# A change to a kernel

A Trainium2 kernel in raw Bass. Each change is traced through the code before it is run; then its result is given, and at the end why.

## The inputs

From the reference program:

~~~python
kernel_name = 'mk_vit_tower_d1_tok_img1024_r4_a7ff59'
~~~

The reference program's inputs, by name, type and shape:

~~~text
x: float32 [64, 3, 64, 64]
L0_tok_W1: float32 [768, 256]
L0_tok_b1: float32 [256]
L0_tok_W2: float32 [256, 256]
L0_tok_b2: float32 [256]
L0_attn_B_w: float32 [64, 256]
L0_attn_C_w: float32 [256, 64]
L0_attn_gate_w: float32 [256, 256]
L0_attn_gate_b: float32 [256]
L0_attn_log_decay: float32 [256]
L0_ffn_rW1: float32 [256, 512]
L0_ffn_rb1: float32 [512]
L0_ffn_rW2: float32 [512, 4]
L0_ffn_rb2: float32 [4]
L0_ffn_We1: float32 [4, 256, 1024]
L0_ffn_be1: float32 [4, 1024]
L0_ffn_We2: float32 [4, 1024, 256]
L0_ffn_be2: float32 [4, 256]
~~~

## The kernel

This version passes the check below. Parts that the changes do not touch are left out, as marked.

~~~python
import concourse.bass as bass
from concourse import mybir
TOKENS, D, KP, S, R, E, HID = 1024, 256, 768, 64, 512, 4, 1024
SEQ = 16
P = 128
G = TOKENS // P
HT = TOKENS // 2
DC, KC, RC, HC = D // P, KP // P, R // P, HID // P
TOPK = 2
NT = (TOPK * TOKENS + E * (P - 1)) // P
NTP = NT + 1
EPS = 1e-5
C_IDENT, C_IOTA, C_TRI, C_ONES = 0, 128, 256, 384
# ... lines 14 to 17 left out
C_PAD = C_TOK1 + G
C_ORDER = C_PAD + 1
C_RESET = C_ORDER + E * 2 * E
C_NEGHALF = C_RESET + E * G
C_COLS = C_NEGHALF + G
V_B1, V_GB, V_LD, V_RB1, V_RW2 = 0, DC, 2 * DC, 3 * DC, 3 * DC + RC
V_COLS = V_RW2 + RC * E
def tower(nc, xT, w1, w2, b2, bw, cw, gw, rw1, rb2, we1, be1, we2, be2, vecs, consts, out):
# ... lines 26 to 28 left out
    AX = mybir.AxisListType
    BASE = 16512
    KB = 1024
    def place(name, shape, at, dt=f32):
        return nc.alloc_sbuf_tensor_at(name, [P] + shape, dt, offset=BASE + int(at * KB))
    w1e_hi = place("w1e_hi", [E, DC, HID], 0, f32r)
    w1e_raw = place("w1e_raw", [E, DC, HID], 32)
    w1e_lo = place("w1e_lo", [E, DC, HID], 32, f32r)
    w2e_hi = place("w2e_hi", [E, HC, D], 64, f32r)
    w2e_raw = place("w2e_raw", [E, HC, D], 96)
    w2e_lo = place("w2e_lo", [E, HC, D], 96, f32r)
    x_hi = place("x_hi", [KC, TOKENS], 64, f32r)
    w1_hi = place("w1_hi", [KC, D], 88, f32r)
    x_raw = place("x_raw", [KC, TOKENS], 96)
# ... lines 43 to 58 stand in the diff
    cst = place("cst", [C_COLS], 149)
    vec = place("vec", [V_COLS], 151.75)
    rb2_bc = place("rb2_bc", [E], 151.875)
    decay = place("decay", [DC], 151.90625)
# ... lines 63 to 71 left out
    rw1_hi = place("rw1_hi", [DC, R], 152.75, f32r)
    rw1_raw = place("rw1_raw", [DC, R], 156.75)
    rw1_lo = place("rw1_lo", [DC, R], 156.75, f32r)
    gw_hi = place("gw_hi", [DC, D], 160.75, f32r)
    gw_raw = place("gw_raw", [DC, D], 162.75)
    gw_lo = place("gw_lo", [DC, D], 162.75, f32r)
    w2_hi = place("w2_hi", [DC, D], 164.75, f32r)
    w2_raw = place("w2_raw", [DC, D], 166.75)
    w2_lo = place("w2_lo", [DC, D], 166.75, f32r)
    cw_hi = place("cw_hi", [D], 168.75, f32r)
    cw_raw = place("cw_raw", [D], 169.75)
    cw_lo = place("cw_lo", [D], 169.75, f32r)
    bw_st = place("bw_st", [DC, 2 * S], 170.75, f32r)
    bw_raw = place("bw_raw", [DC, S], 206.75)
    h = place("h", [G, D], 171.75)
    xn = place("xn", [G, D], 179.75)
    h1_hi = place("h1_hi", [DC, TOKENS], 187.75, f32r)
    h1_raw = place("h1_raw", [DC, TOKENS], 195.75)
# ... lines 90 to 109 stand in the diff
    tstart = place("tstart", [E], RT + 2.0625)
    reach = place("reach", [NTP, E - 1], RT + 2.125)
    e_f = place("e_f", [NTP], RT + 2.375)
# ... lines 113 to 118 left out
    hi2 = place("hi2", [2 * G], RT + 3.25)
    lo2 = place("lo2", [2 * G], RT + 3.3125)
    vals = place("vals", [2 * G, 3], RT + 3.375)
# ... lines 122 to 130 stand in the diff
    xg_lo = place("xg_lo", [2, DC, P], 177.75, f32r)
    hpre = place("hpre", [2, HID], 179.75)
    hT_hi = place("hT_hi", [2, HC, P], 187.75, f32r)
    hT_raw = place("hT_raw", [2, HC, P], 195.75)
    hT_lo = place("hT_lo", [2, HC, P], 195.75, f32r)
    xg = place("xg", [2, D], 203.75)
    xn_rows = nc.dram_tensor("xn_rows", [TOKENS, D], f32, kind="Internal").ap()
# ... lines 138 to 145 stand in the diff
    wsm_hi_ok, wsm_ok = sem("wsm_hi_ok"), sem("wsm_ok")
    w1e_hi_ok, w1e_ok = sem("w1e_hi_ok"), sem("w1e_ok")
    w2e_hi_ok, w2e_ok = sem("w2e_hi_ok"), sem("w2e_ok")
# ... lines 149 to 155 stand in the diff
    c_done, attn_ok, attnT_done, h2_ok = sem("c_done"), sem("attn_ok"), sem("attnT_done"), sem("h2_ok")
    router_done, rh_hi_ok, rh_ok = sem("router_done"), sem("rh_hi_ok"), sem("rh_ok")
    rh_used, logitsT_ok, logits_done, rw2_ok = sem("rh_used"), sem("logitsT_ok"), sem("logits_done"), sem("rw2_ok")
    shifted_ok, exp_ok, mask_ok, counts_done = sem("shifted_ok"), sem("exp_ok"), sem("mask_ok"), sem("counts_done")
    onehot_ok, table_done, emap_ok, idx_ok = sem("onehot_ok"), sem("table_done"), sem("emap_ok"), sem("idx_ok")
    xn_stored, h2_stored, zero_ok = sem("xn_stored"), sem("h2_stored"), sem("zero_ok")
# ... lines 162 to 165 left out
    y_ok, yw_ok, scattered = sem("y_ok"), sem("yw_ok"), sem("scattered")
    dve_step = sem("dve_step")
    ident = cst[:, C_IDENT:C_IDENT + P]
    def half(k):
        return slice(k * HT, (k + 1) * HT)
    def rows(g):
# ... lines 172 to 187 stand in the diff
            sp.dma_start(gw_raw[:, :, :], gw.rearrange("(c p) n -> p c n", p=P)).then_inc(mid_in, 16)
            sp.dma_start(rw1_raw[:, :, :], rw1.rearrange("(c p) n -> p c n", p=P)).then_inc(mid_in, 16)
            sp.dma_start(rb2_bc[:, :], rb2.partition_broadcast(P)).then_inc(mid_in, 16)
            for e in range(E):
                sp.dma_start(w1e_raw[:, e], we1[e].rearrange("(c p) n -> p c n", p=P)).then_inc(w1e_in[e], 16)
            sp.dma_start(be2_bc[:, :, :], be2.partition_broadcast(P)).then_inc(be_in, 16)
            sp.wait_ge(embed_done, 2 * DC)
            for e in range(E):
                sp.dma_start(w2e_raw[:, e], we2[e].rearrange("(c p) n -> p c n", p=P)).then_inc(w2e_in[e], 16)
            sp.wait_ge(zero_ok, 1)
            sp.dma_start(out[TOKENS:TOKENS + P, :], zero[:, :]).then_inc(h2_stored, 16)
            for k in range(2):
                gs = slice(4 * k, 4 * k + 4)
                sp.wait_ge(h2_ok, 4 * (k + 1))
                sp.dma_start(out[half(k), :].rearrange("(g p) n -> p g n", p=P), h[:, gs, :]).then_inc(h2_stored, 16)
                sp.wait_ge(xn_v_ok, 4 + 2 * (k + 1))
                sp.wait_ge(xn_a_ok, 4 + 2 * (k + 1))
                sp.dma_start(xn_rows[half(k), :].rearrange("(g p) n -> p g n", p=P), xn[:, gs, :]).then_inc(xn_stored, 16)
            sp.wait_ge(rh_used, 2 * RC)
# ... lines 207 to 213 stand in the diff
                nc.gpsimd.tensor_tensor(rstd[:, 4 * k:4 * k + 4], veps[:, 4 * k:4 * k + 4],
# ... lines 215 to 231 stand in the diff
                w2e_low(e)
            pool.wait_ge(idx_ok, 1)
# ... lines 234 to 258 left out
        @block.scalar
        def _(act):
# ... lines 261 to 293 stand in the diff
                    nc.scalar.activation(xn[:, g, :], h[:, g, :], ACT.Identity, bias=shift[:, g:g + 1],
                                         scale=rstd[:, g:g + 1]).then_inc(xn_a_ok, 1)
            def xT_high(n):
# ... lines 297 to 349 stand in the diff
            def gelu(j, par, first):
                for n in range(2):
# ... lines 352 to 386 left out
        def _(dve):
            steps = [0]
            V = nc.vector
            def then(ins):
                steps[0] += 1
                ins.then_inc(dve_step, 1)
# ... lines 393 to 416 stand in the diff
                for g in gs:
                    last = V.bn_stats(stats[:, g, :], h[:, g, :])
                then(last)
                for g in gs:
                    last = V.bn_aggr(mv[:, g, :], stats[:, g, :])
                then(last)
                V.tensor_scalar(veps[:, 4 * k:4 * k + 4], mv[:, 4 * k:4 * k + 4, 1], EPS, None,
                                ALU.add).then_inc(veps_ok, 1)
                dve.wait_ge(rstd_ok, n + 1)
                V.scalar_tensor_tensor(shift[:, 4 * k:4 * k + 4], mv[:, 4 * k:4 * k + 4, 0], -1.0,
                                       rstd[:, 4 * k:4 * k + 4], ALU.mult, ALU.mult).then_inc(shift_ok, 1)
                for g in gs[0:2]:
                    V.tensor_scalar(xn[:, g, :], h[:, g, :], mv[:, g, 0:1], rstd[:, g:g + 1], ALU.subtract,
                                    ALU.mult).then_inc(xn_v_ok, 1)
            def xT_low(n):
                k = n % 2
# ... lines 433 to 483 stand in the diff
                return steps[0]
            def up(ap, n):
                return ap.unsqueeze(2).broadcast_to([P, ap.shape[1], n])
            def lead(ap, n):
                return ap.unsqueeze(1).broadcast_to([P, n, ap.shape[1]])
# ... lines 489 to 512 stand in the diff
            then(V.tensor_reduce(lsum[:, :], ex[:, :, :], AX.X, ALU.add))
            then(V.reciprocal(lrec[:, :], lsum[:, :]))
            V.tensor_tensor(pr[:, :, :], ex[:, :, :], up(lrec[:, :], E), ALU.mult)
# ... lines 516 to 548 left out
            V.tensor_tensor(oh_hi[:, :, :], up(hi2[:, :], NTP), lead(cst[:, C_IOTA20:C_IOTA20 + NTP], 2 * G),
                            ALU.is_equal)
            for a in range(2):
                V.tensor_copy(vals[:, a * G:(a + 1) * G, 0], cst[:, C_TOK1:C_TOK1 + G])
# ... lines 553 to 570 stand in the diff
            V.tensor_copy(e_of_tile[:, :], e_f[:, :]).then_inc(emap_ok, 1)
            dve.wait_ge(table_done, 1)
            then(V.tensor_copy(tab[:, :, :], bank[0][:, 0:3 * NTP].rearrange("p (k j) -> p k j", k=3)))
            V.tensor_scalar(gather_idx[:, :], tab[:, 0, :], -1.0, 0.0, ALU.add, ALU.max).then_inc(idx_ok, 1)
# ... lines 575 to 626 left out
        def _(pe):
            T = nc.tensor
            def three(dst, st_hi, st_lo, mv_hi, mv_lo, first, last):
# ... lines 630 to 656 stand in the diff
                    for g in range(4 * k, 4 * k + 4):
                        if g % 4 < 2:
                            pe.wait_ge(xn_v_ok, 2 * n + g % 4 + 1)
                        else:
# ... lines 661 to 746 stand in the diff
                    pe.wait_ge(xg_ok, j)
                for c in range(DC):
                    ins = T.transpose(bank[3][:, c * P:(c + 1) * P], xg[:, par, c * P:(c + 1) * P], ident)
                ins.then_inc(xgT_done, 1)
# ... lines 751 to 772 left out
            def down_proj(j, par, first):
# ... lines 774 to 776 left out
                for hc in range(HC):
# ... lines 778 to 781 left out
                    ins = three(bank[par][:, 0:D], hT_hi[:, par, hc, :], hT_lo[:, par, hc, :], w_hi, w_lo,
                                hc == 0, hc == HC - 1)
# ... lines 784 to 797 stand in the diff
                for par in range(2):
                    i = 2 * m + par
# ... lines 800 to 816 left out
    xT = a["x"].reshape(64, 3, gh, 16, gh, 16).transpose(1, 3, 5, 0, 2, 4).reshape(KC, P, TOKENS)
# ... lines 818 to 824 left out
    consts = np.concatenate([
        np.eye(P), one * (p + 1), p[:, None] < p[None, :], np.ones((P, P)), one * (P * np.arange(1, NT + 1)),
        one * np.arange(NTP), one * (P * np.arange(G)), p[:, None] + P * np.arange(G) + 1, p[:, None] + TOKENS + 1,
        one * np.stack([e[None, :] > e[:, None], e[None, :] < e[:, None]], axis=1).reshape(1, -1),
        one * (np.arange(E * G) % G != 0), np.full((P, G), -0.5)], axis=1).astype(np.float32)
# ... lines 830 to 842 left out
~~~

## The check

Each version is built for the chip and then run in the instruction-level simulator with its race detector on. The run must end, and the outputs must be finite and agree with the reference within bounds. A version can fail by a data race, a semaphore race, a deadlock, NaN or inf, wrong values, a read of memory that it has not written, or a refusal by the build. The simulator fills memory that was never written with NaN and refuses most reads of bytes that still belong to an earlier tile. The race detector takes semaphore waits and drains, with what follows from them, as order. Queue order serves between TensorE's matmuls and transposes, except in the row-tile case below; on another engine it does not order a compute instruction's write after an earlier compute instruction's read, whatever the distance. It also counts as data races, when nothing orders them, two engines on one PSUM bank and 32-partition quadrant, reads included; two matmuls from different row tiles of one tiling mode into one bank and quadrant; and two Pool instructions in which different Q7 cores both read or both write the same 16 partitions, the cores being counted from each operand's start partition. A wait on an engine's compute instruction covers its earlier compute instructions. Most reads of SBUF or PSUM bytes last written under another tensor's name are refused, padding included.

## Change 1, to the kernel above

~~~diff
--- before.py
+++ after.py
@@ -43,16 +43,17 @@
     x_lo = place("x_lo", [KC, TOKENS], 96, f32r)
     w1_raw = place("w1_raw", [KC, D], 120)
     w1_lo = place("w1_lo", [KC, D], 120, f32r)
-    scan_out = place("scan_out", [DC, TOKENS], 64)
-    bu_hi = place("bu_hi", [TOKENS], 80, f32r)
-    bu_lo = place("bu_lo", [TOKENS], 84, f32r)
+    bu_hi = place("bu_hi", [TOKENS], 72, f32r)
+    bu_lo = place("bu_lo", [TOKENS], 76, f32r)
+    scan_out = place("scan_out", [DC, TOKENS], 80)
     gate = place("gate", [DC, TOKENS], 88)
+    carry = place("carry", [HT], 142)
+    powers = place("powers", [DC, SEQ], 207.25)
     rh_hi = place("rh_hi", [4, HT], 128, f32r)
     rh_raw = place("rh_raw", [4, HT], 136)
     rh_lo = place("rh_lo", [4, HT], 136, f32r)
     rw2_st = place("rw2_st", [RC, P], 203.75, f32r)
     logitsT = place("logitsT", [TOKENS], 164.75)
-    warm = place("warm", [P + HT], 179.75, mybir.dt.bfloat16)
     be1_bc = place("be1_bc", [E, HID], 128)
     be2_bc = place("be2_bc", [E, D], 144)
     b2_bc = place("b2_bc", [D], 148)
@@ -90,20 +91,20 @@
     h1_lo = place("h1_lo", [DC, TOKENS], 195.75, f32r)
     xT_hi = place("xT_hi", [DC, TOKENS], 187.75, f32r)
     xT_lo = place("xT_lo", [DC, TOKENS], 195.75, f32r)
-    carry = place("carry", [HT], 64 + 8)
-    powers = place("powers", [DC, SEQ], 64 + 10)
     zero = place("zero", [D], 205.75)
+    unused = place("unused", [1], 207.5)
+    CH = 168.75
+    lg = place("lg", [G, E], CH)
+    lmax = place("lmax", [G], CH + .125)
+    lsum = place("lsum", [G], CH + .15625)
+    lrec = place("lrec", [G], CH + .1875)
+    ex = place("ex", [G, E], CH + .25)
+    pr = place("pr", [G, E], CH + .375)
+    beats = place("beats", [G, E, 2, E], CH + .5)
+    rank = place("rank", [G, E], CH + 1.5)
+    mask = place("mask", [E, G], CH + 1.625)
+    incl = place("incl", [E, G], CH + 1.75)
     RT = 152.75
-    lg = place("lg", [G, E], RT)
-    lmax = place("lmax", [G], RT + .125)
-    lsum = place("lsum", [G], RT + .15625)
-    lrec = place("lrec", [G], RT + .1875)
-    ex = place("ex", [G, E], RT + .25)
-    pr = place("pr", [G, E], RT + .375)
-    beats = place("beats", [G, E, 2, E], RT + .5)
-    rank = place("rank", [G, E], RT + 1.5)
-    mask = place("mask", [E, G], RT + 1.625)
-    incl = place("incl", [E, G], RT + 1.75)
     full = place("full", [E, G], RT + 1.875)
     ntile = place("ntile", [E], RT + 2)
     base = place("base", [E], RT + 2.03125)
@@ -122,9 +123,9 @@
     thr_ge = place("thr_ge", [2 * G, NT], RT + 3.75)
     oh_hi = place("oh_hi", [2 * G, NTP], RT + 5)
     tab_rhs = place("tab_rhs", [2 * G, 3, NTP], RT + 6.25, f32r)
-    oh_lo = place("oh_lo", [2 * G, P], RT + 10, f32r)
-    tab = place("tab", [3, NTP], RT + 18)
-    padz = place("padz", [NTP], RT + 18.25)
+    oh_lo = place("oh_lo", [2 * G, P], 187.75, f32r)
+    tab = place("tab", [3, NTP], RT + 10)
+    padz = place("padz", [NTP], RT + 10.25)
     y = place("y", [2, D], 171.75)
     y_w = place("y_w", [2, D], 173.75)
     xg_hi = place("xg_hi", [2, DC, P], 175.75, f32r)
@@ -138,8 +139,8 @@
     bank = [nc.alloc_psum_tensor(f"bank{i}", [P, 512], f32) for i in range(8)]
     def sem(name):
         return nc.alloc_semaphore(name)
-    x_in = [sem(f"x_in{k}") for k in range(KC)]
-    vec_in, small_in, mid_in, be_in = sem("vec_in"), sem("small_in"), sem("mid_in"), sem("be_in")
+    x_in = [sem(f"x_in{n}") for n in range(2 * KC)]
+    vec_in, w2_in, cst_in, mid_in, be_in = sem("vec_in"), sem("w2_in"), sem("cst_in"), sem("mid_in"), sem("be_in")
     w1e_in = [sem(f"w1e_in{e}") for e in range(E)]
     w2e_in = [sem(f"w2e_in{e}") for e in range(E)]
     x_hi_ok, x_ok = sem("x_hi_ok"), sem("x_ok")
@@ -149,7 +150,7 @@
     embed_done, silu_done, h1_ok = sem("embed_done"), sem("silu_done"), sem("h1_ok")
     tok_done, h_ok = sem("tok_done"), sem("h_ok")
     veps_ok, rstd_ok, shift_ok = sem("veps_ok"), sem("rstd_ok"), sem("shift_ok")
-    xn_v_ok, xn_a_ok, warm_ok = sem("xn_v_ok"), sem("xn_a_ok"), sem("warm_ok")
+    xn_v_ok, xn_a_ok, rw1_ok = sem("xn_v_ok"), sem("xn_a_ok"), sem("rw1_ok")
     xnT_done, xT_hi_ok, xT_ok = sem("xnT_done"), sem("xT_hi_ok"), sem("xT_ok")
     bu_done, bu_hi_ok, bu_ok = sem("bu_done"), sem("bu_hi_ok"), sem("bu_ok")
     gate_done, gate_ok, decay_ok = sem("gate_done"), sem("gate_ok"), sem("decay_ok")
@@ -172,16 +173,19 @@
         return slice(g * P, (g + 1) * P)
     def bf(ap):
         return ap.bitcast(f32)
+    RB = (4, 5, 1)
     FULL = range(4, 18)
     with nc.Block() as block:
         @block.sync
         def _(sp):
             for k in range(KC):
-                sp.dma_start(x_raw[:, k, :], xT[k, :, :]).then_inc(x_in[k], 16)
+                sp.dma_start(x_raw[:, k, half(0)], xT[k, :, half(0)]).then_inc(x_in[k], 16)
                 sp.dma_start(w1_raw[:, k, :], w1[k * P:(k + 1) * P, :]).then_inc(x_in[k], 16)
-            sp.dma_start(w2_raw[:, :, :], w2.rearrange("(c p) n -> p c n", p=P)).then_inc(small_in, 16)
-            sp.dma_start(b2_bc[:, :], b2.partition_broadcast(P)).then_inc(small_in, 16)
-            sp.dma_start(cst[:, :], consts[:, :]).then_inc(small_in, 16)
+            sp.dma_start(w2_raw[:, :, :], w2.rearrange("(c p) n -> p c n", p=P)).then_inc(w2_in, 16)
+            for k in range(KC):
+                sp.dma_start(x_raw[:, k, half(1)], xT[k, :, half(1)]).then_inc(x_in[KC + k], 16)
+            sp.dma_start(b2_bc[:, :], b2.partition_broadcast(P)).then_inc(cst_in, 16)
+            sp.dma_start(cst[:, :], consts[:, :]).then_inc(cst_in, 16)
             sp.dma_start(bw_raw[:, :, :], bw.rearrange("(c p) n -> p c n", p=P)).then_inc(mid_in, 16)
             sp.dma_start(cw_raw[0:S, :], cw[:, :]).then_inc(mid_in, 16)
             sp.dma_start(cw_raw[S:2 * S, :], cw[:, :]).then_inc(mid_in, 16)
@@ -207,7 +211,6 @@
             sp.dma_start(be1_bc[:, :, :], be1.partition_broadcast(P)).then_inc(be_in, 16)
         @block.gpsimd
         def _(pool):
-            nc.gpsimd.memset(zero[:, :], 0.0).then_inc(zero_ok, 1)
             def inverse_deviation(n):
                 k = n % 2
                 pool.wait_ge(veps_ok, n + 1)
@@ -215,17 +218,23 @@
                                         cst[:, C_NEGHALF:C_NEGHALF + 4], ALU.pow).then_inc(rstd_ok, 1)
             def w1e_low(e):
                 pool.wait_ge(w1e_hi_ok, e + 1)
-                nc.gpsimd.tensor_tensor(w1e_lo[:, e], w1e_raw[:, e], bf(w1e_hi[:, e]), ALU.subtract).then_inc(w1e_ok, 1)
+                for c in range(DC):
+                    nc.gpsimd.tensor_tensor(w1e_lo[:, e, c], w1e_raw[:, e, c], bf(w1e_hi[:, e, c]),
+                                            ALU.subtract).then_inc(w1e_ok, 1)
             def w2e_low(e):
-                pool.wait_ge(w2e_hi_ok, e + 1)
-                nc.gpsimd.tensor_tensor(w2e_lo[:, e], w2e_raw[:, e], bf(w2e_hi[:, e]), ALU.subtract).then_inc(w2e_ok, 1)
-            pool.wait_ge(small_in, 48)
+                for s in (slice(0, 4), slice(4, 8)):
+                    pool.wait_ge(w2e_hi_ok, 2 * e + s.start // 4 + 1)
+                    nc.gpsimd.tensor_tensor(w2e_lo[:, e, s], w2e_raw[:, e, s], bf(w2e_hi[:, e, s]),
+                                            ALU.subtract).then_inc(w2e_ok, 1)
+            pool.wait_ge(cst_in, 32)
             inverse_deviation(0)
+            pool.wait_ge(wsm_hi_ok, 6)
+            nc.gpsimd.tensor_tensor(rw1_lo[:, :, :], rw1_raw[:, :, :], bf(rw1_hi[:, :, :]), ALU.subtract).then_inc(rw1_ok, 1)
             inverse_deviation(1)
             w1e_low(0)
             w1e_low(1)
+            inverse_deviation(2)
             w1e_low(2)
-            inverse_deviation(2)
             inverse_deviation(3)
             w1e_low(3)
             for e in range(E):
@@ -261,33 +270,27 @@
             def hi_part(dst, src, done):
                 nc.scalar.activation(dst, src, ACT.Copy).then_inc(done, 1)
             act.dma_start(vec[:, :], vecs[:, :]).then_inc(vec_in, 16)
-            for k in range(KC):
-                act.wait_ge(x_in[k], 32)
-                nc.scalar.activation(w1_hi[:, k, :], w1_raw[:, k, :], ACT.Copy)
-                hi_part(x_hi[:, k, :], x_raw[:, k, :], x_hi_ok)
-            act.wait_ge(small_in, 48)
-            hi_part(w2_hi[:, :, :], w2_raw[:, :, :], wsm_hi_ok)
-            act.wait_ge(vec_in, 16)
-            for k in range(2):
-                for oc in range(DC):
-                    act.wait_ge(embed_done, k * DC + oc + 1)
-                    b = bank[k * DC + oc]
-                    nc.scalar.activation(h1_raw[:, oc, half(k)], b[:, :], ACT.Silu, bias=vec[:, V_B1 + oc:V_B1 + oc + 1])
-                    nc.scalar.activation(h1_hi[:, oc, half(k)], b[:, :], ACT.Silu,
-                                         bias=vec[:, V_B1 + oc:V_B1 + oc + 1]).then_inc(silu_done, 1)
-            act.wait_ge(mid_in, 96)
-            hi_part(bw_st[:, :, 0:S], bw_raw[:, :, :], wsm_hi_ok)
-            hi_part(gw_hi[:, :, :], gw_raw[:, :, :], wsm_hi_ok)
-            hi_part(cw_hi[:, :], cw_raw[:, :], wsm_hi_ok)
-            act.wait_ge(rw2_ok, 1)
-            hi_part(rw2_st[:, :, 0:E], vec[:, V_RW2:V_RW2 + RC * E].rearrange("p (c e) -> p c e", e=E), wsm_hi_ok)
-            nc.scalar.activation(decay[:, :], vec[:, V_LD:V_LD + DC], ACT.Sigmoid).then_inc(decay_ok, 1)
+            def table(fn):
+                nc.scalar.activation(unused[:, :], vec[:, 0:1], fn)
+            def x_high(hf, k):
+                n = hf * KC + k
+                act.wait_ge(x_in[n], 32 if hf == 0 else 16)
+                if hf == 0:
+                    nc.scalar.activation(w1_hi[:, k, :], w1_raw[:, k, :], ACT.Copy)
+                hi_part(x_hi[:, k, half(hf)], x_raw[:, k, half(hf)], x_hi_ok)
+            def silu(k, oc):
+                act.wait_ge(embed_done, k * DC + oc + 1)
+                b = bank[k * DC + oc]
+                nc.scalar.activation(h1_raw[:, oc, half(k)], b[:, :], ACT.Silu, bias=vec[:, V_B1 + oc:V_B1 + oc + 1])
+                nc.scalar.activation(h1_hi[:, oc, half(k)], b[:, :], ACT.Silu,
+                                     bias=vec[:, V_B1 + oc:V_B1 + oc + 1]).then_inc(silu_done, 1)
             def w1e_high(e):
                 act.wait_ge(w1e_in[e], 16)
                 hi_part(w1e_hi[:, e], w1e_raw[:, e], w1e_hi_ok)
             def w2e_high(e):
                 act.wait_ge(w2e_in[e], 16)
-                hi_part(w2e_hi[:, e], w2e_raw[:, e], w2e_hi_ok)
+                for s in (slice(0, 4), slice(4, 8)):
+                    hi_part(w2e_hi[:, e, s], w2e_raw[:, e, s], w2e_hi_ok)
             def normalise(n):
                 act.wait_ge(shift_ok, n + 1)
                 for g in range(4 * (n % 2) + 2, 4 * (n % 2) + 4):
@@ -297,53 +300,86 @@
                 for c in range(DC):
                     act.wait_ge(xnT_done, n * DC + c + 1)
                     hi_part(xT_hi[:, c, half(n % 2)], bank[(n % 2) * DC + c][:, :], xT_hi_ok)
-            w1e_high(0)
-            w1e_high(1)
-            normalise(0)
-            normalise(1)
-            xT_high(0)
-            w1e_high(2)
-            xT_high(1)
             def bu_high(k):
                 act.wait_ge(bu_done, k + 1)
-                hi_part(bu_hi[:, half(k)], bank[4 + k][:, :], bu_hi_ok)
+                hi_part(bu_hi[:, half(k)], bank[2 * k][:, :], bu_hi_ok)
             def gates(k, oc):
                 act.wait_ge(gate_done, k * DC + oc + 1)
-                nc.scalar.activation(gate[:, oc, half(k)], bank[6 + oc][:, :], ACT.Sigmoid,
+                nc.scalar.activation(gate[:, oc, half(k)], bank[4 + 2 * k + oc][:, :], ACT.Sigmoid,
                                      bias=vec[:, V_GB + oc:V_GB + oc + 1]).then_inc(gate_ok, 1)
-            bu_high(0)
-            bu_high(1)
-            gates(0, 0)
-            gates(0, 1)
-            gates(1, 0)
-            gates(1, 1)
-            w1e_high(3)
-            hi_part(rw1_hi[:, :, :], rw1_raw[:, :, :], wsm_hi_ok)
-            act.wait_ge(attn_ok, 2 * DC)
-            w2e_high(0)
-            normalise(2)
-            w2e_high(1)
-            normalise(3)
-            xT_high(2)
-            w2e_high(2)
-            xT_high(3)
-            for n in range(2 * RC):
+            def router(n):
                 rc = n % RC
                 act.wait_ge(router_done, n + 1)
                 if n >= 4:
                     act.wait_ge(rh_used, n - 3)
                 for dst in (rh_raw, rh_hi):
-                    ins = nc.scalar.activation(dst[:, n % 4, :], bank[4 + n % 4][:, :], ACT.Gelu,
+                    ins = nc.scalar.activation(dst[:, n % 4, :], bank[RB[n % 3]][:, :], ACT.Gelu,
                                                bias=vec[:, V_RB1 + rc:V_RB1 + rc + 1])
                 ins.then_inc(rh_hi_ok, 1)
-                if n % RC == 1 and n > RC:
-                    act.wait_ge(rh_used, RC)
-                    nc.scalar.activation(logitsT[0:2 * E, half(0)], bank[0][0:2 * E, :], ACT.Copy).then_inc(logitsT_ok, 1)
+            act.wait_ge(vec_in, 16)
+            nc.scalar.activation(decay[:, :], vec[:, V_LD:V_LD + DC], ACT.Sigmoid).then_inc(decay_ok, 1)
+            for k in range(KC):
+                x_high(0, k)
+            table(ACT.Silu)
+            x_high(1, 0)
+            act.wait_ge(w2_in, 16)
+            hi_part(w2_hi[:, :, :], w2_raw[:, :, :], wsm_hi_ok)
+            x_high(1, 1)
+            x_high(1, 2)
+            x_high(1, 3)
+            silu(0, 0)
+            silu(0, 1)
+            x_high(1, 4)
+            x_high(1, 5)
+            act.wait_ge(mid_in, 96)
+            hi_part(bw_st[:, :, 0:S], bw_raw[:, :, :], wsm_hi_ok)
+            hi_part(gw_hi[:, :, :], gw_raw[:, :, :], wsm_hi_ok)
+            hi_part(cw_hi[:, :], cw_raw[:, :], wsm_hi_ok)
+            act.wait_ge(rw2_ok, 1)
+            hi_part(rw2_st[:, :, 0:E], vec[:, V_RW2:V_RW2 + RC * E].rearrange("p (c e) -> p c e", e=E), wsm_hi_ok)
+            hi_part(rw1_hi[:, :, :], rw1_raw[:, :, :], wsm_hi_ok)
+            silu(1, 0)
+            normalise(0)
+            silu(1, 1)
+            xT_high(0)
+            table(ACT.Sigmoid)
+            bu_high(0)
+            gates(0, 0)
+            gates(0, 1)
+            w1e_high(0)
+            normalise(1)
+            w1e_high(1)
+            xT_high(1)
+            bu_high(1)
+            gates(1, 0)
+            gates(1, 1)
+            table(ACT.Gelu)
+            w1e_high(2)
+            normalise(2)
+            w1e_high(3)
+            xT_high(2)
+            w2e_high(0)
+            router(0)
+            router(1)
+            normalise(3)
+            router(2)
+            xT_high(3)
+            router(3)
+            w2e_high(1)
+            router(4)
+            act.wait_ge(attn_ok, 2 * DC)
+            w2e_high(2)
+            router(5)
+            act.wait_ge(rh_used, RC)
+            nc.scalar.activation(logitsT[0:2 * E, half(0)], bank[0][0:2 * E, :], ACT.Copy).then_inc(logitsT_ok, 1)
+            router(6)
+            router(7)
             act.wait_ge(rh_used, 2 * RC)
-            nc.scalar.activation(logitsT[0:2 * E, half(1)], bank[1][0:2 * E, :], ACT.Copy).then_inc(logitsT_ok, 1)
-            act.wait_ge(shifted_ok, 1)
+            nc.scalar.activation(logitsT[0:2 * E, half(1)], bank[2][0:2 * E, :], ACT.Copy).then_inc(logitsT_ok, 1)
+            act.wait_ge(shifted_ok, 2)
             nc.scalar.activation(ex[:, :, :], lg[:, :, :], ACT.Exp).then_inc(exp_ok, 1)
             w2e_high(3)
+            table(ACT.Gelu)
             def xg_high(j, par):
                 act.wait_ge(xgT_done, j + 1)
                 hi_part(xg_hi[:, par], bank[3][:, 0:D].rearrange("p (c t) -> p c t", c=DC), xg_hi_ok)
@@ -393,24 +429,20 @@
                 dve.wait_ge(dve_step, steps[0])
             def lo_part(dst, src, hi, done):
                 V.tensor_tensor(dst, src, bf(hi), ALU.subtract).then_inc(done, 1)
-            V.memset(warm[:, :], 0.0).then_inc(warm_ok, 1)
+            V.memset(zero[:, :], 0.0).then_inc(zero_ok, 1)
+            then(V.memset(carry[:, :], 1.0))
+            V.memset(carry[:, :].rearrange("p (b t) -> p b t", t=SEQ)[:, :, 0:1], 0.0)
             V.memset(bf(rw2_st[:, :, :]), 0.0).then_inc(rw2_ok, 1)
-            for k in range(KC):
-                dve.wait_ge(x_hi_ok, k + 1)
-                V.tensor_tensor(w1_lo[:, k, :], w1_raw[:, k, :], bf(w1_hi[:, k, :]), ALU.subtract)
-                lo_part(x_lo[:, k, :], x_raw[:, k, :], x_hi[:, k, :], x_ok)
-            dve.wait_ge(wsm_hi_ok, 1)
-            lo_part(w2_lo[:, :, :], w2_raw[:, :, :], w2_hi[:, :, :], wsm_ok)
-            for k in range(2):
+            then(V.memset(powers[:, :, :], 1.0))
+            def x_low(hf, k):
+                dve.wait_ge(x_hi_ok, hf * KC + k + 1)
+                if hf == 0:
+                    V.tensor_tensor(w1_lo[:, k, :], w1_raw[:, k, :], bf(w1_hi[:, k, :]), ALU.subtract)
+                lo_part(x_lo[:, k, half(hf)], x_raw[:, k, half(hf)], x_hi[:, k, half(hf)], x_ok)
+            def h1_low(k):
                 for oc in range(DC):
                     dve.wait_ge(silu_done, k * DC + oc + 1)
                     lo_part(h1_lo[:, oc, half(k)], h1_raw[:, oc, half(k)], h1_hi[:, oc, half(k)], h1_ok)
-            dve.wait_ge(wsm_hi_ok, 5)
-            lo_part(rw2_st[:, :, E:2 * E], vec[:, V_RW2:V_RW2 + RC * E].rearrange("p (c e) -> p c e", e=E),
-                    rw2_st[:, :, 0:E], wsm_ok)
-            lo_part(bw_st[:, :, S:2 * S], bw_raw[:, :, :], bw_st[:, :, 0:S], wsm_ok)
-            lo_part(gw_lo[:, :, :], gw_raw[:, :, :], gw_hi[:, :, :], wsm_ok)
-            lo_part(cw_lo[:, :], cw_raw[:, :], cw_hi[:, :], wsm_ok)
             def normalise(n):
                 k = n % 2
                 gs = range(4 * k, 4 * k + 4)
@@ -433,51 +465,81 @@
                 for c in range(DC):
                     dve.wait_ge(xT_hi_ok, n * DC + c + 1)
                     lo_part(xT_lo[:, c, half(k)], bank[k * DC + c][:, :], xT_hi[:, c, half(k)], xT_ok)
-            for k in range(2):
+            def embedded(k):
                 for g in range(4 * k, 4 * k + 4):
                     dve.wait_ge(tok_done, g + 1)
-                    ins = V.tensor_tensor(h[:, g, :], bank[4 + g % 4][:, 0:D], b2_bc[:, :], ALU.add)
-                    ins.then_inc(h_ok, 1)
+                    V.tensor_tensor(h[:, g, :], bank[4 + g % 4][:, 0:D], b2_bc[:, :], ALU.add).then_inc(h_ok, 1)
                 dve.wait_ge(h_ok, 4 * (k + 1))
-                normalise(k)
-            for k in range(2):
-                xT_low(k)
-            then(V.memset(carry[:, :], 1.0))
-            V.memset(carry[:, :].rearrange("p (b t) -> p b t", t=SEQ)[:, :, 0:1], 0.0)
-            then(V.memset(powers[:, :, :], 1.0))
+            def bu_low(k):
+                dve.wait_ge(bu_hi_ok, k + 1)
+                lo_part(bu_lo[:, half(k)], bank[2 * k][:, :], bu_hi[:, half(k)], bu_ok)
+            def attend(k, oc):
+                n = k * DC + oc
+                dve.wait_ge(c_done, n + 1)
+                gv = gate[:, oc, half(k)].rearrange("p (b t) -> p b t", t=SEQ)
+                sv = scan_out[:, oc, half(k)].rearrange("p (b t) -> p b t", t=SEQ)
+                then(V.tensor_tensor(sv, bank[2 * k + 1 - oc][:, :].rearrange("p (b t) -> p b t", t=SEQ),
+                                     powers[:, oc, :].unsqueeze(1).broadcast_to([P, HT // SEQ, SEQ]), ALU.mult))
+                then(V.tensor_tensor_scan(scan_out[:, oc, half(k)], carry[:, :], scan_out[:, oc, half(k)], 0.0,
+                                          ALU.mult, ALU.add))
+                dve.wait_ge(gate_ok, n + 1)
+                V.tensor_tensor(gv[:, :, 1:SEQ], gv[:, :, 1:SEQ], sv[:, :, 0:SEQ - 1], ALU.mult)
+                V.memset(gv[:, :, 0:1], 0.0).then_inc(attn_ok, 1)
+            def residual(k):
+                for g in range(4 * k, 4 * k + 4):
+                    dve.wait_ge(attnT_done, g + 1)
+                    V.tensor_tensor(h[:, g, :], bank[4 + g // 2][:, (g % 2) * D:(g % 2 + 1) * D], h[:, g, :],
+                                    ALU.add).then_inc(h2_ok, 1)
+                dve.wait_ge(h2_ok, 4 * (k + 1))
+            def rh_low(n):
+                dve.wait_ge(rh_hi_ok, n + 1)
+                lo_part(rh_lo[:, n % 4, :], rh_raw[:, n % 4, :], rh_hi[:, n % 4, :], rh_ok)
+            for k in range(KC):
+                x_low(0, k)
             dve.wait_ge(decay_ok, 1)
             for c in range(DC):
-                last = V.tensor_tensor_scan(powers[:, c, 1:SEQ], decay[:, c:c + 1].broadcast_to([P, SEQ - 1]),
-                                            carry[:, 0:1].broadcast_to([P, SEQ - 1]), 1.0, ALU.mult, ALU.add)
-            then(last)
-            for k in range(2):
-                dve.wait_ge(bu_hi_ok, k + 1)
-                lo_part(bu_lo[:, half(k)], bank[4 + k][:, :], bu_hi[:, half(k)], bu_ok)
-                for oc in range(DC):
-                    n = k * DC + oc
-                    dve.wait_ge(c_done, n + 1)
-                    gv = gate[:, oc, half(k)].rearrange("p (b t) -> p b t", t=SEQ)
-                    sv = scan_out[:, oc, half(k)].rearrange("p (b t) -> p b t", t=SEQ)
-                    then(V.tensor_tensor(sv, bank[n][:, :].rearrange("p (b t) -> p b t", t=SEQ),
-                                         powers[:, oc, :].unsqueeze(1).broadcast_to([P, HT // SEQ, SEQ]), ALU.mult))
-                    then(V.tensor_tensor_scan(scan_out[:, oc, half(k)], carry[:, :], scan_out[:, oc, half(k)], 0.0,
-                                              ALU.mult, ALU.add))
-                    dve.wait_ge(gate_ok, n + 1)
-                    V.tensor_tensor(gv[:, :, 1:SEQ], gv[:, :, 1:SEQ], sv[:, :, 0:SEQ - 1], ALU.mult)
-                    V.memset(gv[:, :, 0:1], 0.0).then_inc(attn_ok, 1)
-            dve.wait_ge(wsm_hi_ok, 6)
-            lo_part(rw1_lo[:, :, :], rw1_raw[:, :, :], rw1_hi[:, :, :], wsm_ok)
-            for k in range(2):
-                for g in range(4 * k, 4 * k + 4):
-                    dve.wait_ge(attnT_done, g + 1)
-                    V.tensor_tensor(h[:, g, :], bank[4 + g % 4][:, 0:D], h[:, g, :], ALU.add).then_inc(h2_ok, 1)
-                dve.wait_ge(h2_ok, 4 * (k + 1))
-                normalise(2 + k)
-            for k in range(2):
-                xT_low(2 + k)
-            for n in range(2 * RC):
-                dve.wait_ge(rh_hi_ok, n + 1)
-                lo_part(rh_lo[:, n % 4, :], rh_raw[:, n % 4, :], rh_hi[:, n % 4, :], rh_ok)
+                V.tensor_tensor_scan(powers[:, c, 1:SEQ], decay[:, c:c + 1].broadcast_to([P, SEQ - 1]),
+                                     carry[:, 1:2].broadcast_to([P, SEQ - 1]), 1.0, ALU.mult, ALU.mult)
+            x_low(1, 0)
+            dve.wait_ge(wsm_hi_ok, 1)
+            lo_part(w2_lo[:, :, :], w2_raw[:, :, :], w2_hi[:, :, :], wsm_ok)
+            x_low(1, 1)
+            x_low(1, 2)
+            x_low(1, 3)
+            h1_low(0)
+            x_low(1, 4)
+            x_low(1, 5)
+            dve.wait_ge(cst_in, 32)
+            embedded(0)
+            normalise(0)
+            dve.wait_ge(wsm_hi_ok, 5)
+            lo_part(rw2_st[:, :, E:2 * E], vec[:, V_RW2:V_RW2 + RC * E].rearrange("p (c e) -> p c e", e=E),
+                    rw2_st[:, :, 0:E], wsm_ok)
+            lo_part(bw_st[:, :, S:2 * S], bw_raw[:, :, :], bw_st[:, :, 0:S], wsm_ok)
+            lo_part(gw_lo[:, :, :], gw_raw[:, :, :], gw_hi[:, :, :], wsm_ok)
+            lo_part(cw_lo[:, :], cw_raw[:, :], cw_hi[:, :], wsm_ok)
+            h1_low(1)
+            xT_low(0)
+            embedded(1)
+            bu_low(0)
+            normalise(1)
+            attend(0, 0)
+            attend(0, 1)
+            xT_low(1)
+            bu_low(1)
+            residual(0)
+            normalise(2)
+            attend(1, 0)
+            xT_low(2)
+            attend(1, 1)
+            rh_low(0)
+            residual(1)
+            rh_low(1)
+            normalise(3)
+            rh_low(2)
+            xT_low(3)
+            for n in range(3, 2 * RC):
+                rh_low(n)
             def mark(ins):
                 steps[0] += 1
                 ins.then_inc(dve_step, 1)
@@ -489,24 +551,29 @@
             def ge(ap):
                 return ap.rearrange("p e g -> p g e")
             flat = lambda t: t[:, :, :].rearrange("p e g -> p (e g)")
-            dve.wait_ge(logits_done, 2)
-            parts = bank[2][:, 0:G * 2 * E].rearrange("p (g e) -> p g e", e=2 * E)
-            then(V.tensor_tensor(lg[:, :, :], parts[:, :, 0:E], lead(rb2_bc[:, :], G), ALU.add))
-            then(V.tensor_tensor(lg[:, :, :], parts[:, :, E:2 * E], lg[:, :, :], ALU.add))
-            pj = lg[:, :, :].unsqueeze(2).broadcast_to([P, G, E, E])
-            pe_ = lg[:, :, :].unsqueeze(3).broadcast_to([P, G, E, E])
-            V.tensor_tensor(beats[:, :, :, 0, :], pj, pe_, ALU.is_gt)
-            compared = mark(V.tensor_tensor(beats[:, :, :, 1, :], pj, pe_, ALU.is_ge))
-            topped = mark(V.tensor_reduce(lmax[:, :], lg[:, :, :], AX.X, ALU.max))
-            dve.wait_ge(dve_step, compared)
-            b4 = beats[:, :, :, :, :].rearrange("p g e k j -> p g (e k j)")
-            masked = mark(V.tensor_tensor(b4, b4, lead(cst[:, C_ORDER:C_ORDER + 2 * E * E], G), ALU.mult))
-            dve.wait_ge(dve_step, topped)
-            V.tensor_tensor(lg[:, :, :], lg[:, :, :], up(lmax[:, :], E), ALU.subtract).then_inc(shifted_ok, 1)
-            dve.wait_ge(dve_step, masked)
-            then(V.tensor_reduce(rank[:, :, :], beats[:, :, :, :, :].rearrange("p g e k j -> p g e (k j)"), AX.X,
-                                 ALU.add))
-            then(V.tensor_scalar(ge(mask[:, :, :]), rank[:, :, :], TOPK - 0.5, None, ALU.is_lt))
+            def choose(k):
+                s = slice(4 * k, 4 * k + 4)
+                n = 4
+                dve.wait_ge(logits_done, k + 1)
+                parts = bank[6][:, 0:G * 2 * E].rearrange("p (g e) -> p g e", e=2 * E)[:, s]
+                then(V.tensor_tensor(lg[:, s, :], parts[:, :, 0:E], lead(rb2_bc[:, :], n), ALU.add))
+                then(V.tensor_tensor(lg[:, s, :], parts[:, :, E:2 * E], lg[:, s, :], ALU.add))
+                pj = lg[:, s, :].unsqueeze(2).broadcast_to([P, n, E, E])
+                pe_ = lg[:, s, :].unsqueeze(3).broadcast_to([P, n, E, E])
+                V.tensor_tensor(beats[:, s, :, 0, :], pj, pe_, ALU.is_gt)
+                compared = mark(V.tensor_tensor(beats[:, s, :, 1, :], pj, pe_, ALU.is_ge))
+                topped = mark(V.tensor_reduce(lmax[:, s], lg[:, s, :], AX.X, ALU.max))
+                dve.wait_ge(dve_step, compared)
+                b4 = beats[:, s, :, :, :].rearrange("p g e k j -> p g (e k j)")
+                masked = mark(V.tensor_tensor(b4, b4, lead(cst[:, C_ORDER:C_ORDER + 2 * E * E], n), ALU.mult))
+                dve.wait_ge(dve_step, topped)
+                V.tensor_tensor(lg[:, s, :], lg[:, s, :], up(lmax[:, s], E), ALU.subtract).then_inc(shifted_ok, 1)
+                dve.wait_ge(dve_step, masked)
+                then(V.tensor_reduce(rank[:, s, :], beats[:, s, :, :, :].rearrange("p g e k j -> p g e (k j)"), AX.X,
+                                     ALU.add))
+                then(V.tensor_scalar(ge(mask[:, :, s]), rank[:, s, :], TOPK - 0.5, None, ALU.is_lt))
+            choose(0)
+            choose(1)
             V.tensor_tensor_scan(flat(incl), cst[:, C_RESET:C_RESET + E * G], flat(mask), 0.0, ALU.mult,
                                  ALU.add).then_inc(mask_ok, 1)
             dve.wait_ge(exp_ok, 1)
@@ -553,18 +620,18 @@
             dve.wait_ge(dve_step, w_ready)
             w_high = mark(V.tensor_copy(vals[:, :, 1].bitcast(f32r), w2f))
             dve.wait_ge(dve_step, laned)
-            for a in range(2):
-                s = slice(a * G, (a + 1) * G)
-                if a == 0:
-                    V.tensor_tensor(oh_lo[:, s, :], lead(cst[:, C_IOTA:C_IOTA + P], G), up(lo2[:, s], P), ALU.is_equal)
+            iota = cst[:, C_IOTA:C_IOTA + P]
+            for q in range(4):
+                s = slice(q * G // 2, (q + 1) * G // 2)
+                lanes = V.tensor_tensor(oh_lo[:, s, :], lead(iota, G // 2), up(lo2[:, s], P), ALU.is_equal)
+                if q == 0:
                     dve.wait_ge(dve_step, w_high)
                     then(V.tensor_tensor(vals[:, :, 2], w2f, vals[:, :, 1], ALU.subtract))
-                    V.tensor_tensor(tab_rhs[:, :, :, :], oh_hi[:, :, :].unsqueeze(2).broadcast_to([P, 2 * G, 3, NTP]),
-                                    vals[:, :, :].unsqueeze(3).broadcast_to([P, 2 * G, 3, NTP]),
-                                    ALU.mult).then_inc(onehot_ok, 1)
-                else:
-                    V.tensor_tensor(oh_lo[:, s, :], lead(cst[:, C_IOTA:C_IOTA + P], G), up(lo2[:, s], P),
-                                    ALU.is_equal).then_inc(onehot_ok, 1)
+                if q % 2 == 0:
+                    t = slice(q * G // 2, (q + 2) * G // 2)
+                    lanes = V.tensor_tensor(tab_rhs[:, t, :, :], oh_hi[:, t, :].unsqueeze(2).broadcast_to([P, G, 3, NTP]),
+                                            vals[:, t, :].unsqueeze(3).broadcast_to([P, G, 3, NTP]), ALU.mult)
+                lanes.then_inc(onehot_ok, 1)
             then(V.tensor_tensor(reach[:, :, :], up(cst[:, C_IOTA20:C_IOTA20 + NTP], E - 1),
                                  lead(tstart[:, 1:E], NTP), ALU.is_ge))
             then(V.tensor_reduce(e_f[:, :], reach[:, :, :], AX.X, ALU.add))
@@ -630,27 +697,33 @@
                 T.matmul(dst, st_hi, mv_hi, start=first, stop=False)
                 T.matmul(dst, st_hi, mv_lo, start=False, stop=False)
                 return T.matmul(dst, st_lo, mv_hi, start=False, stop=last)
-            pe.wait_ge(warm_ok, 1)
-            for _ in range(14):
-                T.matmul(bank[7][:, :], warm[:, 0:P], warm[:, P:P + HT], start=True, stop=True)
-            for k in range(KC):
-                pe.wait_ge(x_ok, k + 1)
-                for hf in range(2):
-                    for oc in range(DC):
-                        o = slice(oc * P, (oc + 1) * P)
-                        ins = three(bank[hf * DC + oc][:, :], w1_hi[:, k, o], w1_lo[:, k, o],
-                                    x_hi[:, k, half(hf)], x_lo[:, k, half(hf)], k == 0, k == KC - 1)
-                        if k == KC - 1:
-                            ins.then_inc(embed_done, 1)
-            pe.wait_ge(wsm_ok, 1)
-            for g in range(G):
-                pe.wait_ge(h1_ok, DC * (g // 4 + 1))
-                if g >= 4:
-                    pe.wait_ge(h_ok, g - 3)
-                for c in range(DC):
-                    ins = three(bank[4 + g % 4][:, 0:D], h1_hi[:, c, rows(g)], h1_lo[:, c, rows(g)],
-                                w2_hi[:, c, :], w2_lo[:, c, :], c == 0, c == DC - 1)
-                ins.then_inc(tok_done, 1)
+            def keep_warm(count):
+                z = zero[:, :].bitcast(mybir.dt.bfloat16)
+                for _ in range(count):
+                    T.matmul(bank[7][:, :], z[:, 0:P], z, start=True, stop=True)
+            def embed(hf, k):
+                x = slice(hf * HT, (hf + 1) * HT)
+                pe.wait_ge(x_hi_ok, hf * KC + k + 1)
+                for oc in range(DC):
+                    T.matmul(bank[hf * DC + oc][:, :], w1_hi[:, k, oc * P:(oc + 1) * P], x_hi[:, k, x], start=k == 0,
+                             stop=False)
+                pe.wait_ge(x_ok, hf * KC + k + 1)
+                for oc in range(DC):
+                    o = slice(oc * P, (oc + 1) * P)
+                    T.matmul(bank[hf * DC + oc][:, :], w1_hi[:, k, o], x_lo[:, k, x], start=False, stop=False)
+                    ins = T.matmul(bank[hf * DC + oc][:, :], w1_lo[:, k, o], x_hi[:, k, x], start=False,
+                                   stop=k == KC - 1)
+                    if k == KC - 1:
+                        ins.then_inc(embed_done, 1)
+            def second_layer(k):
+                for g in range(4 * k, 4 * k + 4):
+                    pe.wait_ge(h1_ok, DC * (k + 1))
+                    if g >= 4:
+                        pe.wait_ge(h_ok, g - 3)
+                    for c in range(DC):
+                        ins = three(bank[4 + g % 4][:, 0:D], h1_hi[:, c, rows(g)], h1_lo[:, c, rows(g)],
+                                    w2_hi[:, c, :], w2_lo[:, c, :], c == 0, c == DC - 1)
+                    ins.then_inc(tok_done, 1)
             def transpose_xn(n):
                 k = n % 2
                 for c in range(DC):
@@ -661,86 +734,113 @@
                             pe.wait_ge(xn_a_ok, 2 * n + g % 4 - 1)
                         ins = T.transpose(bank[k * DC + c][:, rows(g % 4)], xn[:, g, c * P:(c + 1) * P], ident)
                     ins.then_inc(xnT_done, 1)
-            transpose_xn(0)
-            transpose_xn(1)
-            pe.wait_ge(wsm_ok, 5)
             def b_proj(k):
                 pe.wait_ge(xT_ok, DC * (k + 1))
-                pe.wait_ge(h_ok, G)
-                dst = bank[4 + k][:, :]
+                dst = bank[2 * k][:, :]
                 for c in range(DC):
                     T.matmul(dst, bw_st[:, c, :], xT_hi[:, c, half(k)], start=c == 0, stop=False)
                     ins = T.matmul(dst, bw_st[:, c, :], xT_lo[:, c, half(k)], start=False, stop=c == DC - 1)
                 ins.then_inc(bu_done, 1)
             def gate_proj(k, oc):
                 o = slice(oc * P, (oc + 1) * P)
-                if k == 1:
-                    pe.wait_ge(gate_ok, oc + 1)
+                pe.wait_ge(h_ok, 5 + 2 * k + oc)
                 for c in range(DC):
-                    ins = three(bank[6 + oc][:, :], gw_hi[:, c, o], gw_lo[:, c, o],
+                    ins = three(bank[4 + 2 * k + oc][:, :], gw_hi[:, c, o], gw_lo[:, c, o],
                                 xT_hi[:, c, half(k)], xT_lo[:, c, half(k)], c == 0, c == DC - 1)
                 ins.then_inc(gate_done, 1)
             def c_proj(k):
                 pe.wait_ge(bu_ok, k + 1)
                 for oc in range(DC):
                     o = slice(oc * P, (oc + 1) * P)
-                    three(bank[k * DC + oc][:, :], cw_hi[:, o], cw_lo[:, o], bu_hi[:, half(k)], bu_lo[:, half(k)],
+                    three(bank[2 * k + 1 - oc][:, :], cw_hi[:, o], cw_lo[:, o], bu_hi[:, half(k)], bu_lo[:, half(k)],
                           True, True).then_inc(c_done, 1)
-            b_proj(0)
-            b_proj(1)
-            gate_proj(0, 0)
-            c_proj(0)
-            gate_proj(0, 1)
-            c_proj(1)
-            gate_proj(1, 0)
-            gate_proj(1, 1)
-            pe.wait_ge(gate_ok, 2 * DC)
-            for g in range(G):
-                pe.wait_ge(attn_ok, DC * (g // 4 + 1))
-                if g >= 4:
-                    pe.wait_ge(h2_ok, g - 3)
-                for c in range(DC):
-                    ins = T.transpose(bank[4 + g % 4][:, c * P:(c + 1) * P], gate[:, c, rows(g)], ident)
-                ins.then_inc(attnT_done, 1)
-            transpose_xn(2)
-            transpose_xn(3)
-            pe.wait_ge(wsm_ok, 6)
+            def turn_back(k):
+                pe.wait_ge(attn_ok, DC * (k + 1))
+                for g in range(4 * k, 4 * k + 4):
+                    for c in range(DC):
+                        ins = T.transpose(bank[4 + g // 2][:, (g % 2) * D + c * P:(g % 2) * D + (c + 1) * P],
+                                          gate[:, c, rows(g)], ident)
+                    ins.then_inc(attnT_done, 1)
             def logits(n):
                 k, rc = divmod(n, RC)
                 pe.wait_ge(rh_ok, n + 1)
-                T.matmul(bank[k][:, :], rw2_st[:, rc, :], rh_hi[:, n % 4, :], start=rc == 0, stop=False)
-                T.matmul(bank[k][:, :], rw2_st[:, rc, :], rh_lo[:, n % 4, :], start=False,
+                T.matmul(bank[2 * k][:, :], rw2_st[:, rc, :], rh_hi[:, n % 4, :], start=rc == 0, stop=False)
+                T.matmul(bank[2 * k][:, :], rw2_st[:, rc, :], rh_lo[:, n % 4, :], start=False,
                          stop=rc == RC - 1).then_inc(rh_used, 1)
-            for n in range(2 * RC):
+            def router(n):
                 k, rc = divmod(n, RC)
                 pe.wait_ge(xT_ok, 2 * DC + DC * (k + 1))
-                pe.wait_ge(h2_ok, G)
-                if n >= 4:
-                    pe.wait_ge(rh_hi_ok, n - 3)
+                if n >= 3:
+                    pe.wait_ge(rh_hi_ok, n - 2)
                 o = slice(rc * P, (rc + 1) * P)
                 for c in range(DC):
-                    ins = three(bank[4 + n % 4][:, :], rw1_hi[:, c, o], rw1_lo[:, c, o],
+                    ins = three(bank[RB[n % 3]][:, :], rw1_hi[:, c, o], rw1_lo[:, c, o],
                                 xT_hi[:, c, half(k)], xT_lo[:, c, half(k)], c == 0, c == DC - 1)
                 ins.then_inc(router_done, 1)
-                if n >= 2:
-                    logits(n - 2)
-            logits(2 * RC - 2)
-            logits(2 * RC - 1)
-            for k in range(2):
+            def turn_logits(k):
                 pe.wait_ge(logitsT_ok, k + 1)
+                pe.wait_ge(h2_ok, G)
                 for g in range(4 * k, 4 * k + 4):
-                    ins = T.transpose(bank[2][:, g * 2 * E:(g + 1) * 2 * E], logitsT[0:2 * E, rows(g)],
+                    ins = T.transpose(bank[6][:, g * 2 * E:(g + 1) * 2 * E], logitsT[0:2 * E, rows(g)],
                                       cst[0:2 * E, C_IDENT:C_IDENT + 2 * E])
                 ins.then_inc(logits_done, 1)
+            pe.wait_ge(zero_ok, 1)
+            keep_warm(10)
+            for k in range(KC):
+                embed(0, k)
+            for k in range(3):
+                embed(1, k)
+            pe.wait_ge(wsm_ok, 1)
+            second_layer(0)
+            for k in range(3, KC):
+                embed(1, k)
+            pe.wait_ge(cst_in, 32)
+            transpose_xn(0)
+            second_layer(1)
+            pe.wait_ge(wsm_ok, 5)
+            b_proj(0)
+            gate_proj(0, 0)
+            gate_proj(0, 1)
+            c_proj(0)
+            transpose_xn(1)
+            b_proj(1)
+            gate_proj(1, 0)
+            turn_back(0)
+            gate_proj(1, 1)
+            c_proj(1)
+            transpose_xn(2)
+            pe.wait_ge(rw1_ok, 1)
+            router(0)
+            router(1)
+            turn_back(1)
+            router(2)
+            logits(0)
+            router(3)
+            logits(1)
+            transpose_xn(3)
+            logits(2)
+            router(4)
+            logits(3)
+            router(5)
+            logits(4)
+            router(6)
+            turn_logits(0)
+            logits(5)
+            router(7)
+            logits(6)
+            logits(7)
+            turn_logits(1)
             pe.wait_ge(mask_ok, 1)
             T.matmul(bank[3][:, 0:E], cst[:, C_TRI:C_TRI + P], incl[:, :, G - 1], start=True, stop=True)
             T.matmul(bank[3][:, E:2 * E], cst[:, C_ONES:C_ONES + P], incl[:, :, G - 1], start=True,
                      stop=True).then_inc(counts_done, 1)
+            keep_warm(24)
             for a in range(2 * G):
-                pe.wait_ge(onehot_ok, a // G + 1)
+                pe.wait_ge(onehot_ok, 2 * a // G + 1)
                 ins = T.matmul(bank[0][:, 0:3 * NTP], oh_lo[:, a, :],
                                tab_rhs[:, a].rearrange("p k j -> p (k j)"), start=a == 0, stop=a == 2 * G - 1)
             ins.then_inc(table_done, 1)
+            keep_warm(10)
             def turn_in(j, par, count):
                 pe.wait_ge(gathered[par], 16 * count)
                 if not isinstance(j, int) or j >= 1:
@@ -784,14 +884,14 @@
                 ins.then_inc(down_done, 1)
             pe.wait_ge(emap_ok, 1)
             turn_in(0, 0, 1)
-            pe.wait_ge(w1e_ok, E)
+            pe.wait_ge(w1e_ok, DC * E)
             for i in range(4):
                 up_proj(i, i % 2, i == 0)
                 turn_in(i + 1, (i + 1) % 2, (i + 1) // 2 + 1)
                 if i >= 1:
                     turn(i - 1, (i - 1) % 2, i - 1 == 0)
                 if i == 2:
-                    pe.wait_ge(w2e_ok, E)
+                    pe.wait_ge(w2e_ok, 2 * E)
                 if i >= 2:
                     down_proj(i - 2, i % 2, i - 2 < 2)
             with pe.Fori(FULL.start // 2, FULL.stop // 2) as m:
~~~

### Trace

1. Hunks in order.
 - Layout: `bu_hi` to 72, `bu_lo` to 76, `scan_out` to 80, `carry` to 142, `powers` to 207.25; `warm` removed; `unused` at 207.5; `lg`..`incl` to 168.75; `oh_lo` to 187.75; `tab`/`padz` to RT+10.
 - Semaphores: `x_in` doubled, `w2_in`/`cst_in` replace `small_in`, `rw1_ok` replaces `warm_ok`.
 - SP: x loaded by halves.
 - Pool: `zero` memset removed, `rw1_lo` added, expert low parts split.
 - ACT: reordered, new `table`, banks `2 * k`, `4 + 2 * k + oc` and `RB`.
 - DVE: `zero` memset, new `powers` scan, interleaved `attend`/`residual`/`rh_low`, `choose` per half on bank 6, `oh_lo` in quarters.
 - PE: `embed` by half, `turn_back` on banks 4 to 7 with two groups per bank, `turn_logits` on bank 6, `keep_warm`, new waits.

2. Space. `unused` starts at 16512 + 207.5*1024 = 228992 and takes 4 bytes, below 229376 (224 KiB). `powers` is 128 bytes, 207.25 to 207.375, after `bw_raw` (206.75 to 207.25). The chooser tensors end at 168.75 + 1.875 = 170.625, before `bw_st` at 170.75. `oh_lo` is 16*128*4 = 8 KiB, ending at 195.75. Everything fits.

3. Does `carry` (142 to 144) clash with `rh_raw` slot 3 (136 + 6 = 142)? ACT writes slot 3 in `router(3)`. Earlier in ACT's order, `normalise(3)` waits `shift_ok` 4, which DVE raises after `attend(1, 1)`, whose scan is closed by `then`. The last `carry` read is therefore over.

4. The w2e reuse. `w2e_high(1)` (72 to 80) overwrites `bu_hi`/`bu_lo`. Before it ACT's `xT_high(2)` waits `xnT_done` 6, from `transpose_xn(2)`, which PE issues after `c_proj(1)`. `w2e_high(2)` (80 to 88) follows `attn_ok` 4, after the last `scan_out` read. `w2e_high(3)` (gate) follows `rh_used` 8, after `turn_back(1)`. All three are covered.

5. h1 and xT share 187.75 to 203.75 with one layout. `xT_high(0)` writes half 0 after `xnT_done`, behind `second_layer(0)` on PE; half 1 stays h1 until `transpose_xn(1)`, behind `second_layer(1)`. That closes the overlap by halves.

6. `powers` loses `then(last)`. Is its read in `attend` ordered on DVE? The Trainium skill (VectorE) says the pipeline drain does not make a same-engine read after write safe. `embedded(0)` has `dve.wait_ge(h_ok, 4 * (k + 1))` on DVE's own increments, after the scan, so the write is covered. The values are decay*state*1.0 with `carry[:, 1:2]` = 1, giving powers 1, d, d^2 and so on.

7. `zero`: DVE writes it and raises `zero_ok`; PE waits 1 before `keep_warm(10)`. The bitcast gives 512 bf16 columns into bank 7, one bank. `keep_warm(24)` comes after `h2_ok` 8, so bank 7's residual reads are finished.

8. Counts: `x_in[k]` 32 (x and w1), `x_in[6 + k]` 16, `cst_in` 32 (b2, cst), `mid_in` 6*16 = 96, `wsm_hi_ok` 6 with rw1 sixth, `wsm_ok` 5, `w1e_ok` 2*4 = 8, `w2e_ok` 8. All agree with their waits.

9. Deadlock walk. `second_layer(0)` needs `h1_ok` 2, from `h1_low(0)` after `x_low(1, 3)`; PE has consumed only `x_ok` 9, and ACT runs `silu(0, *)` after `x_high(1, 3)`. `silu(1, 0)` needs `embed(1, 5)`, behind `second_layer(0)`. `normalise(3)` on ACT needs `residual(1)`, from `turn_back(1)`, issued after `router(1)`. No cycle appears.

10. `turn_back` and `residual(0)`. PE: `for g in range(4 * k, 4 * k + 4)` transposes into `bank[4 + g // 2][:, (g % 2) * D + c * P:...]`, then `ins.then_inc(attnT_done, 1)`. Trip g=0: bank 4, columns 0 to 255, `attnT_done` 1. Trip g=1: bank 4, columns 256 to 511, `attnT_done` 2. Trips g=2 and g=3 use bank 5. There is no wait between trips; the only one is `attn_ok` 2 at the top. DVE: `dve.wait_ge(attnT_done, g + 1)`, so g=0 waits for 1 and reads bank 4, columns 0 to 255. Does anything order that read against the g=1 transposes?

11. DVE waits ahead of it: `bu_low(1)` waits `bu_hi_ok` 2, which rests on `bu_done` 2, from `b_proj(1)`, before `turn_back(0)`. `gate_ok` and `c_done` are older. None covers g=1. In the other direction PE waits on no `h2_ok` between trips. So DVE's read of bank 4 at g=0 and PE's write of bank 4 at g=1 are unordered, on all 128 partitions. The Trainium skill (PSUM) says a collision goes by bank and quadrant, and disjoint columns do not avoid it. The removed code used `bank[4 + g % 4]`, one bank per group, with an `h2_ok` wait before reuse.

12. Repeats: g=2 against g=3 in bank 5. In `residual(1)`, g=4 waits 5 while g=5 goes into bank 6; the preceding `rh_low(0)` wait rests on `router(0)`, ahead of `turn_back(1)`, so it gives no cover. Groups 6 and 7 do the same in bank 7.

13. Bank 6 in the chooser: `choose(0)` reads it after `logits_done` 1, while `turn_logits(1)` waits only `logitsT_ok` 2 and `h2_ok` 8 before writing bank 6. `logitsT_ok` 2 comes from ACT after `rh_used` 8, which does not depend on DVE's `choose(0)` reads (DVE's last `rh_ok` precedes them). This is a second unordered pair of the same kind.

14. Other banks. `router(0)` on bank 4 waits `xT_ok` 6, behind `residual(0)`. `gate_proj(k, oc)` waits `h_ok` 5 to 8 for banks 4 to 7 in turn. `c_proj(0)` writes banks 1 and 0 after `bu_ok` 1. `logits` on bank 2 follows `xT_ok` 8. These are ordered.

15. Forecast: layout, counts and progress hold, but the paired groups in `turn_back` leave PE writing a bank that DVE is already allowed to read. That is met first, on every schedule, since no wait covers it; bank 6 comes later. A data race on a PSUM bank is expected.

Verdict before the run: it fails with a data race (chance of passing: 5 in 100).

### Result

The version failed with a data race.

~~~text
PsumBankConflict: PSUM bank conflict (core 0): DVE READ(bank4) and the earlier PE WRITE(bank4) both use PSUM bank 4, partitions 0-31, and nothing orders them: the earlier instruction is PE instruction #182 and engine DVE is only synchronized with PE instructions through #180.
Prior Instruction I-1697 :  PE Matmult out=[dt.float32@bank4_set+384:[[512, 128], [1, 128]]] in=[dt.float32@cst_75_set:[[640, 128], [1, 128]], dt.float32@gate_64_set+1152:[[2048, 128], [1, 128]]] start_tensor_calc=True stop_tensor_calc=True is_transpose=True tile_size=(128, 128) tile_position=(0, 0)  update:S[attnT_done]++1
Current Instruction I-847 : DVE TensorTensor wait:S[attnT_done]>=1 out=[dt.float32@h_102_set:[[2048, 128], [1, 256]]] in=[dt.float32@bank4_set:[[512, 128], [1, 256]], dt.float32@h_102_set:[[2048, 128], [1, 256]]] op=AluOpType.add  update:S[h2_ok]++1
~~~

## Trying a fix

Steps 10 and 11 found this: DVE's `residual(0)` add waits `attnT_done` >= 1 and is synchronized through PE #180, while PE #182, a transpose of the next group, writes bank 4 too. Steps 12 and 13 name the repeats. The reads here can have the bank's last write awaited, or separate banks.

~~~diff
--- before.py
+++ after.py
@@ -488,5 +488,5 @@
             def residual(k):
                 for g in range(4 * k, 4 * k + 4):
-                    dve.wait_ge(attnT_done, g + 1)
+                    dve.wait_ge(attnT_done, g // 2 * 2 + 2)
                     V.tensor_tensor(h[:, g, :], bank[4 + g // 2][:, (g % 2) * D:(g % 2 + 1) * D], h[:, g, :],
                                     ALU.add).then_inc(h2_ok, 1)
@@ -556,5 +556,5 @@
                 n = 4
                 dve.wait_ge(logits_done, k + 1)
-                parts = bank[6][:, 0:G * 2 * E].rearrange("p (g e) -> p g e", e=2 * E)[:, s]
+                parts = bank[6 + k][:, 0:G * 2 * E].rearrange("p (g e) -> p g e", e=2 * E)[:, s]
                 then(V.tensor_tensor(lg[:, s, :], parts[:, :, 0:E], lead(rb2_bc[:, :], n), ALU.add))
                 then(V.tensor_tensor(lg[:, s, :], parts[:, :, E:2 * E], lg[:, s, :], ALU.add))
@@ -782,5 +782,5 @@
                 pe.wait_ge(h2_ok, G)
                 for g in range(4 * k, 4 * k + 4):
-                    ins = T.transpose(bank[6][:, g * 2 * E:(g + 1) * 2 * E], logitsT[0:2 * E, rows(g)],
+                    ins = T.transpose(bank[6 + k][:, g * 2 * E:(g + 1) * 2 * E], logitsT[0:2 * E, rows(g)],
                                       cst[0:2 * E, C_IDENT:C_IDENT + 2 * E])
                 ins.then_inc(logits_done, 1)
~~~

The waits become 2, 2, 4, 4 and 6, 6, 8, 8, so both groups of a bank are complete before DVE reads it, and `turn_back` has no wait that could close a cycle. The second chooser half moves to bank 7: `h2_ok` 8 covers its old readers, and `mask_ok` holds `keep_warm(24)` behind its new ones. No space or count total changes. The remaining risk is a fault that the first one hid, perhaps in left-out lines. Chance of passing: 85 in 100.

The patched version passed the check.

The pass confirms the three hunks together, and shows that no further fault was hidden in the simulator; it was not run on a chip. Neither the `residual` wait nor the bank 7 move was tested alone. The patch cures both kinds of unordered pair. It gives up the overlap of an even group's add with the odd group's transposes in its bank. Raising `attnT_done` only at odd groups in `turn_back`, with matching waits, would also serve.

## Why change 1 failed

The PSUM page of the Trainium skill gives the deciding rule: a conflict goes by bank and quadrant, so disjoint columns do not help. Before the change each group had its own `bank[4 + g % 4]`, with an `h2_ok` wait before reuse, and the chooser read its bank only after `logits_done` 2.

A chip would be harmed if the accesses overlap in time: the page measured `PSUM_COLLISION` and wrong reads for a TensorE write against a VectorE read, disjoint columns included.

The trace in hindsight. Steps 10 and 11 decided it, and both hold.

Step 12's repeats in banks 5 to 7 have the same form, and the patched wait covers them all. Step 13's second fault stands in the code, since `logitsT_ok` 2 does not depend on the read in `choose(0)`. The message does not reach it; the patched version lacks it, using `bank[6 + k]`. The counts and the deadlock walk of steps 8 and 9 are borne out in the simulator by that pass.

To carry over. When a change packs two producer groups into one PSUM bank, check each read against every write to that bank on the same 32-partition quadrants, not just to its own columns: either the reader waits for the write, or the write waits for the read.
